# A change to a kernel

A Trainium2 kernel in raw Bass. Each change is traced through the code before it is run; then its result is given, and at the end why.

## The inputs

From the reference program:

~~~python
kernel_name = 'mk_conv_seq_d2_conv_nchw512_r4_c5bf84'
~~~

The reference program's inputs, by name, type and shape:

~~~text
x: float32 [8, 128, 32, 32]
L0_conv_ln1_g: float32 [128]
L0_conv_ln1_b: float32 [128]
L0_conv_in_w: float32 [384, 128]
L0_conv_in_b: float32 [384]
L0_conv_out_w: float32 [128, 128]
L0_conv_out_b: float32 [128]
L0_conv_ln2_g: float32 [128]
L0_conv_ln2_b: float32 [128]
L0_conv_fc1_w: float32 [256, 128]
L0_conv_fc1_b: float32 [256]
L0_conv_fc2_w: float32 [128, 256]
L0_conv_fc2_b: float32 [128]
L1_conv_wq: float32 [64, 128]
L1_conv_bq: float32 [64]
L1_conv_wk: float32 [64, 128]
L1_conv_bk: float32 [64]
L1_conv_wv: float32 [64, 128]
L1_conv_bv: float32 [64]
L1_conv_wo: float32 [128, 64]
L1_conv_bo: float32 [128]
~~~

## The kernel

This version passes the check below. Parts that the changes do not touch are left out, as marked.

~~~python
from contextlib import ExitStack
import concourse.bass as bass
from concourse import mybir
F32 = mybir.dt.float32
F32R = mybir.dt.float32r
BF16 = mybir.dt.bfloat16
ACT = mybir.ActivationFunctionType
ALU = mybir.AluOpType
AXIS_X = mybir.AxisListType.X
IMAGES, C, SIDE = 8, 128, 32
WIN = 8
KEYS = WIN * WIN
TOKENS = SIDE * SIDE
HALF = TOKENS // 2
WH = HALF // KEYS
PAIRS = WH // 2
HEADS, DH = 8, 16
QUADS = 4
HIDDEN = 256
E = 64
# ... lines 21 to 23 left out
Q_, K_, O_, F1_, F2_ = 0, 1, 2, 3, 5
class Loop:
    def __init__(self, eng, i):
        self.eng, self.i, self.kept = eng, i, {}
    def number(self, a, b):
        if isinstance(self.i, int):
            return a * self.i + b
        if (a, b) not in self.kept:
            self.kept[a, b] = self.eng.snap(self.i * a + b)
        return self.kept[a, b]
    def half(self, c):
        return Half(self, c)
# ... lines 36 to 38 left out
    def image(self, c, times=1):
        return self.number(times, times * (c + 1))
    def follows(self, c):
        return not isinstance(self.i, int) or self.i + c >= 0
class Half:
    tiles, cols, early = range(4), slice(0, HALF), False
    def __init__(self, loop, c):
        self.loop, self.c, self.par = loop, c, c % 2
    def n(self, back=0, times=1):
        return self.loop.number(2 * times, times * (self.c - back + 1))
    def of_parity(self, back=0, times=1):
# ... lines 50 to 55 stand in the diff
        self.part, self.early = part, part == 0
        self.tiles, self.cols = range(2 * part, 2 * part + 2), slice(part * HALF // 2, (part + 1) * HALF // 2)
    def n(self, back=0, times=1):
        return times * (2 * IMAGES - back + (0 if back else self.part))
def build(nc, x, ln1_g, ln1_b, in_w, in_b, out_w, out_b, ln2_g, ln2_b, fc1_w, fc1_b, fc2_w, fc2_b,
          wq, bq, wk, bk, wv, bv, wo, bo, out):
    ctx = ExitStack()
    with ctx:
        def sb(name, shape, dt=F32):
            return ctx.enter_context(nc.sbuf_tensor(name, shape, dt))
        def sem(name):
            return ctx.enter_context(nc.semaphore(name))
        def sems(name, n):
            return [sem(f"{name}{k}") for k in range(n)]
# ... lines 70 to 77 left out
        G1, B1, G2, B2, INB, OUTB, FC1B, FC2B, BO, BQ = 0, 1, 2, 3, 4, 7, 8, 10, 11, 12
        kv_bias = sb("kv_bias", [128, 2 * E])
        wT = sb("wT", [128, 10, C])
        w_full = sb("w_full", [128, 7, C])
        wh = sb("wh", [128, 7, C], F32R)
        wl = sb("wl", [128, 7, C], F32R)
        wv_cols = sb("wv_cols", [128, C])
# ... lines 85 to 87 left out
        head_a = sb("head_a", [128, 2])
        ident = sb("ident", [128, 128])
# ... lines 90 to 95 stand in the diff
        mv1 = sb("mv1", [128, 4, 2])
        rstd1 = sb("rstd1", [128, 4])
        xn_tok = sb("xn_tok", [128, 4, C])
        xn = sb("xn", [C, HALF])
        xn_h = sb("xn_h", [C, HALF], F32R)
        xn_l = sb("xn_l", [C, HALF], F32R)
        q_h = sb("q_h", [C, HALF], F32R)
        q_l = sb("q_l", [C, HALF], F32R)
        k_h = sb("k_h", [C, HALF], F32R)
        k_l = sb("k_l", [C, HALF], F32R)
        v_tok = sb("v_tok", [128, PAIRS, C])
        qd_h = sb("qd_h", [C, 2, QUADS, HALF], F32R)
        qd_l = sb("qd_l", [C, 2, QUADS, HALF], F32R)
        kd_h = sb("kd_h", [C, 2, WH, 2, KEYS], F32R)
        kd_l = sb("kd_l", [C, 2, WH, 2, KEYS], F32R)
# ... lines 111 to 141 left out
        p_score = bank("p_score")
        p_scoreT = bank("p_scoreT")
        p_attn = bank("p_attn")
# ... lines 145 to 151 stand in the diff
        ob_kept, w_scaled, w_high, w_ready = sem("ob_kept"), sem("w_scaled"), sem("w_high"), sem("w_ready")
        x_dma = sems("x_dma", 2)
        x_res_set = sem("x_res_set")
        xT_ready, ln1_stats, ln1_mv, ln1_var, ln1_rstd, xn_tok_set = (
            sem("xT_ready"), sem("ln1_stats"), sem("ln1_mv"), sem("ln1_var"), sem("ln1_rstd"), sem("xn_tok_set"))
        xnT_ready, xn_high, xn_low, xn_full = sem("xnT_ready"), sem("xn_high"), sem("xn_low"), sem("xn_full")
        q_ready, q_high, q_low, k_ready, k_high, k_low = (
            sem("q_ready"), sem("q_high"), sem("q_low"), sem("k_ready"), sem("k_high"), sem("k_low"))
        v_ready, v_kept = sem("v_ready"), sem("v_kept")
        q_high_dma, q_low_dma, v_dma = sem("q_high_dma"), sem("q_low_dma"), sem("v_dma")
        kd_high, kd_low = sems("kd_high", 2), sems("kd_low", 2)
        score_ready, max_ready, max_wide_ready = sems("score_ready", 4), sems("max_ready", 4), sems("max_wide_ready", 4)
        scoreT_ready, probs_ready = sems("scoreT_ready", 4), sems("probs_ready", 4)
        attn_ready, inv_ready, o_tok_ready = sems("attn_ready", 4), sems("inv_ready", 4), sems("o_tok_ready", 4)
        oT_ready, o_high, o_low, proj_ready, y1_ready = (
            sem("oT_ready"), sem("o_high"), sem("o_low"), sem("proj_ready"), sem("y1_ready"))
        yT_ready, ln2_stats, ln2_mv, ln2_var, ln2_rstd, yn_tok_set = (
            sem("yT_ready"), sem("ln2_stats"), sem("ln2_mv"), sem("ln2_var"), sem("ln2_rstd"), sem("yn_tok_set"))
        ynT_ready, yn_high, yn_low = sem("ynT_ready"), sem("yn_high"), sem("yn_low")
        fc1_ready, hid_high, hid_full, hid_low = sems("fc1_ready", 2), sems("hid_high", 2), sems("hid_full", 2), sems("hid_low", 2)
        fc2_ready, y2_ready, y2_high, y2_low = sem("fc2_ready"), sem("y2_ready"), sem("y2_high"), sem("y2_low")
        kv_ready, kv_kept = sem("kv_ready"), sem("kv_kept")
        kvT_ready, kvT_kept, bT_ready, bT_kept = sem("kvT_ready"), sem("kvT_kept"), sem("bT_ready"), sem("bT_kept")
        mT_ready, mT_kept, m_high, m_low, d_kept = sem("mT_ready"), sem("mT_kept"), sem("m_high"), sem("m_low"), sem("d_kept")
        fin_ready, fin_kept = sems("fin_ready", 2), sems("fin_kept", 2)
# ... lines 177 to 183 stand in the diff
            return half.rearrange("p (v win row c) -> p v win row c", v=2, win=4, row=WIN)[:, v]
        def in_rows(half, v):
# ... lines 186 to 191 stand in the diff
            step_even(first, more=True, c=False)
            step_odd(first, more=True, d=False)
# ... lines 194 to 202 left out
        def _(sp):
            def load(dst, src, done=w_dma):
                sp.dma_start(dst, src).then_inc(done, 16)
            def column(v, n=1):
                return v.rearrange("(n p) -> p n", n=n)
# ... lines 208 to 218 stand in the diff
            with nc.allow_non_contiguous_dma(reason="biases and gains, one element per partition"):
                load(col(B1), column(ln1_b), qkv_w_dma)
# ... lines 221 to 227 left out
            load(kv_rows[E:2 * E, :], wv)
            load(wo_rows[:, 0:E], wo)
# ... lines 230 to 241 stand in the diff
                    sp.wait_ge(scoreT_ready[PAIRS - 1], h.n(2))
                for j in range(QUADS):
                    head_pair = slice(32 * j, 32 * j + 32)
                    sp.dma_start(qd_h[head_pair, h.par, j, :].bitcast(F32), q_h[head_pair, :].bitcast(F32)
                                 ).then_inc(q_high_dma, 16)
                sp.wait_ge(q_low, h.n())
                for j in range(QUADS):
                    head_pair = slice(32 * j, 32 * j + 32)
                    sp.dma_start(qd_l[head_pair, h.par, j, :].bitcast(F32), q_l[head_pair, :].bitcast(F32)
                                 ).then_inc(q_low_dma, 16)
            def spread_v(h):
                sp.wait_ge(v_kept, h.n())
                if h.follows(2):
                    sp.wait_ge(attn_ready[PAIRS - 1], h.n(2))
                slot = vd[:, h.par].rearrange("row (p win) a d j -> row p win a (d j)", win=2)
                for a in range(2):
                    for win in range(2):
                        sp.dma_start(slot[64 * a:64 * a + 64, :, win, a, 0:KEYS],
                                     v_tok[64 * win:64 * win + 64, :, 64 * a:64 * a + 64]).then_inc(v_dma, 16)
            def store(loop, c):
                for half in range(2):
                    dst = out.rearrange("b c (h row) win -> b h c (row win)", h=2)[loop.number(1, c), half]
# ... lines 264 to 276 stand in the diff
            def step_odd(loop, more, d):
                if more:
# ... lines 279 to 283 left out
            def epilogue(loop):
                store(loop, 0)
                for half in range(2):
                    sp.wait_ge(out_dma[half], 16 * IMAGES)
            images(sp, prologue, step_even, step_odd, epilogue)
        @block.gpsimd
        def _(pool):
            pool.memset(ident[:], 0.0).then_inc(ident_set, 1)
# ... lines 292 to 295 left out
            pool.tensor_scalar(neg_ident[:], ident[:], -1.0, None, ALU.mult).then_inc(const_ready, 1)
# ... lines 297 to 306 stand in the diff
                pool.wait_ge(x_dma[h.par], h.of_parity(times=16))
                if h.follows(2):
# ... lines 309 to 315 stand in the diff
                pool.wait_ge(mv_set, h.n())
# ... lines 317 to 323 left out
            def k_low_block(h):
                if h.follows(2):
                    pool.wait_ge(scoreT_ready[PAIRS - 1], h.n(2))
                pool.wait_ge(k_low, h.n())
                waited()
                pool.tensor_scalar(kd_l[:, h.par, :, 0, :], k_l[:].bitcast(F32).rearrange("p (win k) -> p win k", k=KEYS),
                                   head_a[:, 0:1], None, ALU.mult).then_inc(kd_low[0], 1)
# ... lines 331 to 341 left out
            def rstd1_of(h):
# ... lines 343 to 367 stand in the diff
                    rstd2_of(Part(loop, 0))
                if with_c:
# ... lines 370 to 382 left out
        def _(pe):
            def three_passes(dst, blocks, moving):
# ... lines 385 to 387 left out
                    last = pe.matmul(dst, weight, moving_part, start=k == 0, stop=k == len(passes) - 1)
# ... lines 389 to 405 stand in the diff
                    pe.transpose(p_c[k // 4][:, C * (k % 4):C * (k % 4) + C], weight, ident[:])
                pe.transpose(p_c[1][:, 2 * C:3 * C], wo_rows[:], ident[:]).then_inc(wT_ready, 1)
            def load_biases():
                pe.wait_ge(wT_kept, 2)
                pe.wait_ge(bias_kept, 1)
                for k in range(2):
                    pe.matmul(p_d[:, 3 + k:4 + k], wT[:, 4 + k, :], col(B2), start=True, stop=True)
# ... lines 413 to 438 stand in the diff
                pe.wait_ge(q_low, h.n())
                for p in range(PAIRS):
                    last = pe.matmul(p_a[0][:, C * p:C * p + C], xn[:, C * p:C * p + C], wv_cols[:],
                                     start=True, stop=True)
                last.then_inc(v_ready, 1)
            def b_score(h, p):
                if p == 0:
                    pe.wait_ge(q_high_dma, h.n(times=16 * QUADS))
                    pe.wait_ge(kd_high[0], h.n())
                    pe.wait_ge(kd_high[1], h.n())
                    if h.follows(1):
                        pe.wait_ge(max_ready[PAIRS - 1], h.n(1))
                else:
                    pe.wait_ge(max_ready[p - 1], h.n())
                for j in range(QUADS):
                    for win, rows in ((1, 2 * KEYS), (0, KEYS)):
                        last = pe.matmul(p_score[0:rows, 2 * KEYS * j:2 * KEYS * (j + 1)],
                                         qd_h[:, h.par, j, 2 * KEYS * p:2 * KEYS * p + rows],
                                         kd_h[:, h.par, 2 * p + win], start=True, stop=True)
                last.then_inc(score_ready[p], 1)
            def b_scoreT(h, p):
                if p == 0:
                    pe.wait_ge(q_high_dma, h.n(times=16 * QUADS))
                    pe.wait_ge(kd_high[0], h.n())
                    pe.wait_ge(kd_high[1], h.n())
                    pe.wait_ge(q_low_dma, h.n(times=16 * QUADS))
                    pe.wait_ge(kd_low[0], h.n())
                    pe.wait_ge(kd_low[1], h.n())
                    if h.follows(1):
                        pe.wait_ge(probs_ready[PAIRS - 1], h.n(1))
# ... lines 469 to 554 left out
            def d_bT(loop, c):
                pe.wait_ge(kvT_kept, loop.image(c))
                pe.sem_inc(pe_waits, 1)
# ... lines 558 to 563 stand in the diff
                if half == 0:
# ... lines 565 to 572 left out
            def prologue(loop):
# ... lines 574 to 592 stand in the diff
                    c_transpose(c)
# ... lines 594 to 600 stand in the diff
                if with_tail:
                    c_fc2(tail)
                b_attn(b, 0)
                if with_c:
# ... lines 605 to 611 stand in the diff
                b_score(b, 3)
# ... lines 613 to 618 left out
                    d_bT(loop, -1)
# ... lines 620 to 625 stand in the diff
                    c_back(c)
# ... lines 627 to 634 left out
                if with_c:
                    c_fc1(c, 0)
# ... lines 637 to 642 stand in the diff
            def step_odd(loop, more, d):
                step(loop, loop.half(1), more, more, True, d, d, not more)
            def epilogue(loop):
# ... lines 646 to 667 left out
                pe.wait_ge(v_kept, 2 * IMAGES)
# ... lines 669 to 671 left out
        def _(act):
            def load_exp_table(h):
                if h.follows(1):
                    act.wait_ge(exp_table, h.n(1))
                act.activation(table_sink[:, 0:1], ident[:, 0:1], ACT.Exp).then_inc(exp_table, 1)
            def load_silu_table(h):
# ... lines 678 to 683 stand in the diff
                    act.wait_ge(q_ready, h.n(1))
                if h.follows(1):
                    act.wait_ge(v_ready, h.n(1))
                for dst, done in ((xn_h, xn_high), (xn, xn_full)):
                    for v in range(2):
                        last = act.activation(in_windows(dst[:], v), in_rows(p_a[1][:], v), ACT.Copy)
                    last.then_inc(done, 1)
            def a_q(h):
                act.wait_ge(q_ready, h.n())
                if h.follows(1):
                    act.wait_ge(q_high_dma, h.n(1, times=16 * QUADS))
                act.activation(q_h[:], p_a[0][:], ACT.Identity, bias=qkv_b[:, 0:1]).then_inc(q_high, 1)
            def a_k(h):
                act.wait_ge(k_ready, h.n())
                if h.follows(1):
                    act.wait_ge(kd_high[0], h.n(1))
                if h.follows(1):
                    act.wait_ge(kd_high[1], h.n(1))
                act.activation(k_h[:], p_a[1][:], ACT.Identity, bias=qkv_b[:, 1:2]).then_inc(k_high, 1)
            def a_k_block(h, a):
                if h.follows(2):
                    act.wait_ge(scoreT_ready[PAIRS - 1], h.n(2))
                act.wait_ge(k_high, h.n())
                act.activation(kd_h[:, h.par, :, a, :], k_h[:].bitcast(F32).rearrange("p (win k) -> p win k", k=KEYS),
                               ACT.Copy, scale=head_a[:, a:a + 1]).then_inc(kd_high[a], 1)
# ... lines 709 to 752 left out
            def d_out(loop, c, half):
                act.wait_ge(fin_ready[half], loop.image(c))
                if loop.follows(c - 1):
                    act.wait_ge(out_dma[half], loop.image(c - 1, times=16))
# ... lines 757 to 760 left out
            def prologue(loop):
# ... lines 762 to 768 stand in the diff
                a_k(a)
# ... lines 770 to 792 stand in the diff
                    c_o(Part(loop, 0))
# ... lines 794 to 824 left out
            images(act, prologue, step_even, step_odd, epilogue)
# ... lines 826 to 853 stand in the diff
            def head_columns():
                dve.wait_ge(ident_set, 2)
                heads = ident[:].rearrange("p (j a d) -> p a j d", j=QUADS, a=2)
# ... lines 857 to 872 stand in the diff
                    last = dve.bn_stats(stats[:, t, :], src[:, C * t:C * t + C])
                last.then_inc(stats_set, 1)
# ... lines 875 to 882 left out
            def normalise(h, dst, src, mv, rstd, rstd_set, done, read):
                dve.wait_ge(rstd_set, h.n())
                if h.follows(1):
                    dve.wait_ge(read, h.n(1))
                for t in h.tiles:
                    last = dve.tensor_scalar(dst[:, t, :], src[:, C * t:C * t + C], mv[:, t, 0:1], rstd[:, t:t + 1],
# ... lines 889 to 905 stand in the diff
                dve.wait_ge(q_high, h.n())
                if h.follows(1):
                    dve.wait_ge(q_low_dma, h.n(1, times=16 * QUADS))
                dve.scalar_tensor_tensor(q_l[:], p_a[0][:], qkv_b[:, 0:1], q_h[:].bitcast(F32),
                                         ALU.add, ALU.subtract).then_inc(q_low, 1)
            def a_k(h):
                dve.wait_ge(k_high, h.n())
                if h.follows(1):
                    dve.wait_ge(kd_low[0], h.n(1))
                if h.follows(1):
# ... lines 916 to 927 stand in the diff
                    if h.follows(1):
# ... lines 929 to 1014 left out
            def d_out_last(loop):
                dve.wait_ge(fin_ready[1], loop.image(0))
                dve.wait_ge(out_dma[1], loop.image(-1, times=16))
                for v in range(2):
                    last = dve.tensor_scalar(in_rows(out_sb[:, 1, :], v), in_windows(p_a[0][:], v), d_col[:, 0:1],
# ... lines 1020 to 1046 stand in the diff
                b_widen(b, 1)
# ... lines 1048 to 1065 stand in the diff
                    d_kvT(loop, -1)
                if with_c:
# ... lines 1068 to 1087 left out
                if with_last:
# ... lines 1089 to 1094 stand in the diff
            def step_odd(loop, more, d):
# ... lines 1096 to 1138 left out
~~~

## The check

Each version is built for the chip and then run in the instruction-level simulator with its race detector on. The run must end, and the outputs must be finite and agree with the reference within bounds. A version can fail by a data race, a semaphore race, a deadlock, NaN or inf, wrong values, a read of memory that it has not written, or a refusal by the build. The simulator fills memory that was never written with NaN and refuses most reads of bytes that still belong to an earlier tile.

## Change 1, to the kernel above

~~~diff
--- before.py
+++ after.py
@@ -50,6 +50,10 @@
         return self.loop.number(times, times * ((self.c - back) // 2 + 1))
     def follows(self, back):
         return not isinstance(self.loop.i, int) or 2 * self.loop.i + self.c - back >= 0
+    def first_image(self):
+        return not self.follows(2)
+    def second(self):
+        return self.follows(1) and not self.follows(2)
 class Part(Half):
     def __init__(self, loop, part):
         super().__init__(loop, 1)
@@ -90,6 +94,7 @@
         neg_ident = sb("neg_ident", [128, 128], BF16)
         minus_half = sb("minus_half", [128, 4])
         table_sink = sb("table_sink", [128, 3])
+        x_first = sb("x_first", [C, 2, HALF])
         x_in = sb("x_in", [C, 2, HALF])
         x_res = sb("x_res", [C, 2, HALF])
         stats1 = sb("stats1", [128, 4, 6])
@@ -145,7 +150,7 @@
         p_a = [bank("p_a0"), bank("p_a1")]
         p_c = [bank("p_c0"), bank("p_c1")]
         p_d = bank("p_d")
-        qkv_w_dma, w_dma = sem("qkv_w_dma"), sem("w_dma")
+        qkv_w_dma, w_dma, w_late_dma = sem("qkv_w_dma"), sem("w_dma"), sem("w_late_dma")
         ident_set, const_ready = sem("ident_set"), sem("const_ready")
         q_zero_set, v_const_set = sems("q_zero_set", 2), sem("v_const_set")
         wT_ready, wT_kept, bias_ready, bias_kept = sem("wT_ready"), sem("wT_kept"), sem("bias_ready"), sem("bias_kept")
@@ -177,7 +182,7 @@
         out_dma = sems("out_dma", 2)
         exp_table, silu_table = sem("exp_table"), sem("silu_table")
         pool_waits, pe_waits, dve_waits = sem("pool_waits"), sem("pe_waits"), sem("dve_waits")
-        QKV_W_LOADS, W_LOADS = 4, 17
+        QKV_W_LOADS, W_LOADS, W_LATE_LOADS = 4, 12, 5
         def col(k, n=1, rows=128):
             return cols[0:rows, k:k + n]
         def in_windows(half, v):
@@ -186,6 +191,10 @@
             return half.rearrange("p (v row win c) -> p v win row c", v=2, row=WIN, win=4)[:, v]
         def c_banks(h):
             return p_a if h.early else p_c
+        def x_of(h):
+            return (x_first if h.first_image() else x_in)[:, h.par, :]
+        def norm_banks(h):
+            return p_c if h.second() else p_a
         def images(eng, prologue, step_even, step_odd, epilogue):
             prologue(Loop(eng, 0))
             first, last = Loop(eng, 0), Loop(eng, IMAGES - 1)
@@ -208,11 +217,11 @@
             x_rows = x.rearrange("b c (h row) win -> b h c (row win)", h=2)
             def load_x(h):
                 src = x_rows[h.loop.number(1, h.c // 2), h.par]
-                if h.follows(2):
+                if h.follows(4):
                     sp.wait_ge(xT_ready, h.n(2))
-                if h.follows(2):
+                if h.follows(4):
                     sp.wait_ge(x_res_set, h.n(2))
-                sp.dma_start(x_in[:, h.par, :], src).then_inc(x_dma[h.par], 16)
+                sp.dma_start(x_of(h), src).then_inc(x_dma[h.par], 16)
             first = Loop(sp, 0)
             load_x(first.half(0))
             load(in_w_rows[:], in_w.rearrange("(n p) c -> p n c", n=3), qkv_w_dma)
@@ -230,12 +239,26 @@
             load(wo_rows[:, E:2 * E], wo)
             load(wq_rows[:], wq)
             with nc.allow_non_contiguous_dma(reason="biases and gains, one element per partition"):
-                for k, v, n in ((OUTB, out_b, 1), (G2, ln2_g, 1), (B2, ln2_b, 1), (FC1B, fc1_b, 2), (FC2B, fc2_b, 1),
-                                (BO, bo, 1)):
+                for k, v, n in ((OUTB, out_b, 1), (G2, ln2_g, 1), (B2, ln2_b, 1), (FC1B, fc1_b, 2)):
                     load(col(k, n), column(v, n))
-                load(col(BQ, rows=E), column(bq))
-            load(kv_bias[:, 0:E], bass.AP(bk.tensor, 0, [[0, 128], [1, E]]))
-            load(kv_bias[:, E:2 * E], bass.AP(bv.tensor, 0, [[0, 128], [1, E]]))
+            def load_late():
+                with nc.allow_non_contiguous_dma(reason="biases, one element per partition"):
+                    load(col(FC2B), column(fc2_b), w_late_dma)
+                    load(col(BO), column(bo), w_late_dma)
+                    load(col(BQ, rows=E), column(bq), w_late_dma)
+                load(kv_bias[:, 0:E], bass.AP(bk.tensor, 0, [[0, 128], [1, E]]), w_late_dma)
+                load(kv_bias[:, E:2 * E], bass.AP(bv.tensor, 0, [[0, 128], [1, E]]), w_late_dma)
+            def spread_first_q(h):
+                sp.wait_ge(q_high, h.n())
+                for j in range(2):
+                    head_pair = slice(32 * j, 32 * j + 32)
+                    sp.dma_start(qd_h[head_pair, h.par, j, :].bitcast(F32), q_h[head_pair, :].bitcast(F32)
+                                 ).then_inc(q_high_dma, 16)
+                sp.wait_ge(q_low, h.n())
+                for j in range(3):
+                    head_pair = slice(32 * j, 32 * j + 32)
+                    sp.dma_start(qd_l[head_pair, h.par, j, :].bitcast(F32), q_l[head_pair, :].bitcast(F32)
+                                 ).then_inc(q_low_dma, 16)
             def spread_q(h):
                 sp.wait_ge(q_high, h.n())
                 if h.follows(2):
@@ -264,13 +287,15 @@
                     sp.wait_ge(fin_kept[half], loop.image(c))
                     sp.dma_start(dst, out_sb[:, half, :]).then_inc(out_dma[half], 16)
             def prologue(loop):
+                load_x(loop.half(2))
                 sp.wait_ge(q_zero_set[0], 2)
-                spread_q(loop.half(0))
+                spread_first_q(loop.half(0))
                 sp.wait_ge(v_const_set, 5)
                 spread_v(loop.half(0))
+                load_late()
                 sp.wait_ge(q_zero_set[1], 2)
             def step_even(loop, more, c):
-                if more:
+                if more and c:
                     load_x(loop.half(2))
                 spread_q(loop.half(1))
                 spread_v(loop.half(1))
@@ -297,10 +322,9 @@
             pool.memset(minus_half[:], -0.5).then_inc(const_ready, 1)
             pool.memset(vd[:], 0.0).then_inc(v_const_set, 1)
             pool.wait_ge(v_const_set, 1)
-            for a in range(2):
-                for s in range(2):
+            def set_sum_columns(s):
+                for a in range(2):
                     pool.memset(vd[64 * a:64 * a + 64, s, :, a, DH, :], 1.0).then_inc(v_const_set, 1)
-            pool.wait_ge(v_const_set, 5)
             def waited():
                 pool.sem_inc(pool_waits, 1)
             def residual(h):
@@ -309,7 +333,7 @@
                     pool.wait_ge(y1_ready, h.n(2))
                 waited()
                 for v in range(2):
-                    last = pool.tensor_scalar(in_windows(x_res[:, h.par, :], v), in_rows(x_in[:, h.par, :], v),
+                    last = pool.tensor_scalar(in_windows(x_res[:, h.par, :], v), in_rows(x_of(h), v),
                                               out_b2[:, 0:1], None, ALU.add)
                 last.then_inc(x_res_set, 1)
             def rstd(h, mv, mv_set, var_set, out_, out_set, read):
@@ -343,25 +367,52 @@
                 rstd(h, mv1, ln1_mv, ln1_var, rstd1, ln1_rstd, xn_tok_set)
             def rstd2_of(h):
                 rstd(h, mv2, ln2_mv, ln2_var, rstd2, ln2_rstd, yn_tok_set)
+            def qkv_weights_low():
+                pool.wait_ge(w_high, 1)
+                pool.tensor_tensor(wl[:, 0:2], w_full[:, 0:2], wh[:, 0:2].bitcast(F32), ALU.subtract).then_inc(w_ready, 1)
+            def weights_low():
+                pool.wait_ge(w_high, 2)
+                pool.tensor_tensor(wl[:, 2:7], w_full[:, 2:7], wh[:, 2:7].bitcast(F32), ALU.subtract).then_inc(w_ready, 1)
+            def spread_first_q(h):
+                pool.wait_ge(q_zero_set[0], 2)
+                pool.wait_ge(q_high, h.n())
+                for j in range(2, QUADS):
+                    head_pair = slice(32 * j, 32 * j + 32)
+                    pool.dma_start(qd_h[head_pair, h.par, j, :].bitcast(F32), q_h[head_pair, :].bitcast(F32)
+                                   ).then_inc(q_high_dma, 16)
+                pool.wait_ge(q_low, h.n())
+                head_pair = slice(32 * (QUADS - 1), 32 * QUADS)
+                pool.dma_start(qd_l[head_pair, h.par, QUADS - 1, :].bitcast(F32), q_l[head_pair, :].bitcast(F32)
+                               ).then_inc(q_low_dma, 16)
             def prologue(loop):
                 rstd1_of(loop.half(0))
+                qkv_weights_low()
+                pool.wait_ge(w_ready, 1)
+                set_sum_columns(0)
+                set_sum_columns(1)
+                pool.wait_ge(v_const_set, 5)
+                rstd1_of(loop.half(1))
+                spread_first_q(loop.half(0))
                 pool.memset(qd_h[:, 1].bitcast(F32), 0.0).then_inc(q_zero_set[1], 1)
                 pool.memset(qd_l[:, 1].bitcast(F32), 0.0).then_inc(q_zero_set[1], 1)
-                k_low_block(loop.half(0))
-                rstd1_of(loop.half(1))
-                pool.wait_ge(ob_kept, 1)
-                residual(loop.half(0))
             def step(loop, b, with_a, with_next, with_c, with_tail, with_last=False):
                 a, next_a, c, tail = loop.half(b.c + 1), loop.half(b.c + 2), loop.half(b.c - 1), loop.half(b.c - 2)
                 if with_tail:
                     y2_low_part(tail)
                 if with_c:
                     rstd2_of(c)
+                if with_c and not with_tail:
+                    residual(b)
+                if with_a and with_c:
+                    residual(a)
                 if with_a:
-                    residual(a)
                     k_low_block(a)
                 if with_next:
                     rstd1_of(next_a)
+                if not with_c:
+                    weights_low()
+                    pool.wait_ge(ob_kept, 1)
+                    residual(b)
                 if with_c:
                     hidden_low(c, 0)
                 if with_last:
@@ -389,17 +440,20 @@
                 return last
             def weights(b):
                 return wh[:, b, :], wl[:, b, :]
-            def load_qkv_weights():
+            def load_qkv_weights(other):
                 pe.wait_ge(qkv_w_dma, 16 * QKV_W_LOADS)
                 for k in range(3):
                     last = pe.transpose(p_score[:, C * k:C * k + C], in_w_rows[:, k, :], ident[:])
                 last.then_inc(wT_ready, 1)
+                a_transpose(other)
                 pe.wait_ge(wT_kept, 1)
                 for k in range(3):
                     last = pe.matmul(p_d[:, k:k + 1], wT[:, k, :], col(B1), start=True, stop=True)
                 last.then_inc(bias_ready, 1)
             def load_weights():
                 pe.wait_ge(w_dma, 16 * W_LOADS)
+                pe.wait_ge(xn_tok_set, 2)
+                pe.wait_ge(xn_full, 2)
                 blocks = [out_w_rows[:]] + [fc1_rows[:, k, :] for k in range(2)] + \
                          [fc2_rows[:, 0:C], fc2_rows[:, C:2 * C]] + [kv_rows[:]]
                 for k, weight in enumerate(blocks):
@@ -413,26 +467,31 @@
                 pe.matmul(p_d[:, 8:9], wT[:, 3, :], qkv_b[:, 2:3], start=True, stop=True).then_inc(bias_ready, 1)
             def a_transpose(h):
                 pe.wait_ge(x_dma[h.par], h.of_parity(times=16))
-                if h.follows(1):
+                if h.follows(2):
                     pe.wait_ge(v_kept, h.n(1))
                 for t in range(4):
-                    last = pe.transpose(p_a[0][:, C * t:C * t + C], x_in[:, h.par, C * t:C * t + C], ident[:])
+                    last = pe.transpose(norm_banks(h)[0][:, C * t:C * t + C], x_of(h)[:, C * t:C * t + C], ident[:])
                 last.then_inc(xT_ready, 1)
             def a_back(h):
                 pe.wait_ge(xn_tok_set, h.n())
-                if h.follows(1):
+                if h.follows(2):
                     pe.wait_ge(k_high, h.n(1))
-                if h.follows(1):
+                if h.follows(2):
                     pe.wait_ge(k_low, h.n(1))
                 for t in range(4):
-                    last = pe.transpose(p_a[1][:, C * t:C * t + C], xn_tok[:, t, :], ident[:])
+                    last = pe.transpose(norm_banks(h)[1][:, C * t:C * t + C], xn_tok[:, t, :], ident[:])
                 last.then_inc(xnT_ready, 1)
             def a_q(h):
                 pe.wait_ge(xn_high, h.n())
                 pe.wait_ge(xn_low, h.n())
+                if h.second():
+                    pe.wait_ge(v_kept, h.n(1))
                 three_passes(p_a[0][:], [weights(Q_)], [(xn_h[:], xn_l[:])]).then_inc(q_ready, 1)
             def a_k(h):
                 pe.wait_ge(xn_full, h.n())
+                if h.second():
+                    pe.wait_ge(k_high, h.n(1))
+                    pe.wait_ge(k_low, h.n(1))
                 three_passes(p_a[1][:], [weights(K_)], [(xn_h[:], xn_l[:])]).then_inc(k_ready, 1)
             def a_v(h):
                 pe.wait_ge(q_high, h.n())
@@ -558,6 +617,8 @@
                 pe.matmul(p_d[0:E, 0:C], kvT[:], wT[:, 9, :], start=True, stop=True).then_inc(bT_ready, 1)
             def d_mT(loop, c):
                 pe.wait_ge(bT_kept, loop.image(c))
+                if not loop.follows(c - 1):
+                    pe.wait_ge(w_late_dma, 16 * W_LATE_LOADS)
                 pe.matmul(p_d[:, 0:C], wq_rows[:], bT[:], start=True, stop=True)
                 pe.matmul(p_d[:, C:C + 1], bT[:], col(BQ, rows=E), start=True, stop=True).then_inc(mT_ready, 1)
             def d_final(loop, c, half, dst):
@@ -574,19 +635,19 @@
                 a = loop.half(0)
                 pe.wait_ge(ident_set, 2)
                 a_transpose(a)
-                load_qkv_weights()
+                load_qkv_weights(loop.half(1))
                 a_back(a)
                 pe.wait_ge(w_ready, 1)
                 a_q(a)
                 a_k(a)
+                a_back(loop.half(1))
                 a_v(a)
-                load_weights()
-                a_transpose(loop.half(1))
-                load_biases()
                 pe.wait_ge(const_ready, 4)
             def step(loop, b, with_a, with_next, with_c, with_tail, with_d, with_last=False):
                 a, next_a, c, tail = loop.half(b.c + 1), loop.half(b.c + 2), loop.half(b.c - 1), loop.half(b.c - 2)
                 b_score(b, 0)
+                if not with_c:
+                    a_q(a)
                 if with_a and with_c:
                     a_back(a)
                 if with_c:
@@ -594,7 +655,7 @@
                 b_score(b, 1)
                 b_scoreT(b, 0)
                 if not with_c:
-                    a_back(a)
+                    a_k(a)
                 if with_c:
                     c_project(c)
                 b_score(b, 2)
@@ -605,7 +666,7 @@
                     c_yT(c)
                 if with_tail:
                     c_kv(tail)
-                if with_a:
+                if with_a and with_c:
                     a_q(a)
                     a_k(a)
                 b_scoreT(b, 1)
@@ -620,6 +681,8 @@
                 b_scoreT(b, 2)
                 if with_d:
                     d_mT(loop, -1)
+                if not with_c:
+                    load_weights()
                 if with_next:
                     a_transpose(next_a)
                 if with_c:
@@ -637,6 +700,8 @@
                     c_fc1(c, 1)
                 if with_d:
                     d_final(loop, -1, 1, p_d)
+                if not with_c:
+                    load_biases()
                 b_attn(b, 3)
             def step_even(loop, more, c):
                 step(loop, loop.half(0), True, more, c, c, False)
@@ -678,6 +743,38 @@
                 if h.follows(1):
                     act.wait_ge(silu_table, h.n(1))
                 act.activation(table_sink[:, 1:2], ident[:, 0:1], ACT.Silu).then_inc(silu_table, 1)
+            def load_qkv_weights():
+                act.wait_ge(wT_ready, 1)
+                act.activation(wT[:, 0:3, :], p_score[:, 0:3 * C], ACT.Copy).then_inc(wT_kept, 1)
+                act.wait_ge(wT_kept, 1)
+                act.activation(w_full[:, Q_:K_ + 1, :], wT[:, 0:2, :], ACT.Copy, scale=col(G1)).then_inc(w_scaled, 1)
+                act.activation(wv_cols[:].rearrange("p (a d j) -> p a d j", a=2, d=DH),
+                               wT[:, 2, :].rearrange("p (j a d) -> p a d j", j=QUADS, a=2), ACT.Copy, scale=col(G1))
+                act.wait_ge(w_scaled, 1)
+                act.activation(wh[:, 0:2], w_full[:, 0:2], ACT.Copy).then_inc(w_high, 1)
+            def load_weights():
+                act.wait_ge(wT_ready, 2)
+                act.activation(wT[:, 3:7, :], p_c[0][:], ACT.Copy)
+                act.activation(wT[:, 7:10, :], p_c[1][:, 0:3 * C], ACT.Copy).then_inc(wT_kept, 1)
+                act.wait_ge(wT_kept, 2)
+                act.activation(w_full[:, O_, :], wT[:, 3, :], ACT.Copy)
+                act.activation(w_full[:, F1_:F1_ + 2, :], wT[:, 4:6, :], ACT.Copy, scale=col(G2))
+                act.activation(w_full[:, F2_:F2_ + 2, :], wT[:, 6:8, :], ACT.Copy).then_inc(w_scaled, 1)
+                act.wait_ge(w_scaled, 2)
+                act.activation(wh[:, 2:7], w_full[:, 2:7], ACT.Copy).then_inc(w_high, 1)
+            def first_xn(h):
+                act.wait_ge(xnT_ready, h.n())
+                if h.follows(1):
+                    act.wait_ge(q_ready, h.n(1))
+                if h.follows(1):
+                    act.wait_ge(v_ready, h.n(1))
+                for v in range(2):
+                    last = act.activation(in_windows(xn_h[:], v), in_rows(norm_banks(h)[1][:], v), ACT.Copy)
+                last.then_inc(xn_high, 1)
+                act.wait_ge(xn_low, h.n())
+                for v in range(2):
+                    last = act.activation(in_windows(xn[:], v), in_rows(norm_banks(h)[1][:], v), ACT.Copy)
+                last.then_inc(xn_full, 1)
             def a_xn(h):
                 act.wait_ge(xnT_ready, h.n())
                 if h.follows(1):
@@ -762,7 +859,10 @@
                 a = loop.half(0)
                 act.wait_ge(ident_set, 2)
                 act.activation(table_sink[:, 2:3], ident[:, 0:1], ACT.Exp)
-                a_xn(a)
+                act.activation(qd_l[:, 0], ident[:, 0:1].unsqueeze(2).to_broadcast([128, QUADS, HALF]), ACT.Copy, scale=0.0
+                               ).then_inc(q_zero_set[0], 1)
+                load_qkv_weights()
+                first_xn(a)
                 act.wait_ge(const_ready, 4)
                 act.wait_ge(bias_kept, 1)
                 a_q(a)
@@ -770,23 +870,32 @@
                 a_k_block(a, 0)
                 a_k_block(a, 1)
                 a_v(a)
+                first_xn(loop.half(1))
             def step(loop, b, with_a, with_next, with_c, with_tail, with_d, with_last=False):
                 a, next_a, c, tail = loop.half(b.c + 1), loop.half(b.c + 2), loop.half(b.c - 1), loop.half(b.c - 2)
                 load_exp_table(b)
-                if with_a:
+                if with_a and with_c:
                     a_xn(a)
+                if not with_c:
+                    a_q(a)
                 b_exp(b, 0)
+                if not with_c:
+                    a_k(a)
+                    a_k_block(a, 0)
                 b_widen(b, 2)
                 if with_tail:
                     c_y2(tail)
-                if with_a:
+                if with_a and with_c:
                     a_q(a)
                     a_k(a)
                 b_exp(b, 1)
+                if with_a and with_c:
+                    a_k_block(a, 0)
                 if with_a:
-                    a_k_block(a, 0)
                     a_v(a)
                 b_exp(b, 2)
+                if not with_c:
+                    load_weights()
                 if with_c:
                     c_yn(c)
                 if with_last:
@@ -826,28 +935,11 @@
         @block.vector
         def _(dve):
             dve.memset(qd_h[:, 0].bitcast(F32), 0.0).then_inc(q_zero_set[0], 1)
-            dve.memset(qd_l[:, 0].bitcast(F32), 0.0).then_inc(q_zero_set[0], 1)
-            def load_qkv_weights():
-                dve.wait_ge(wT_ready, 1)
-                dve.tensor_copy(wT[:, 0:3, :], p_score[:, 0:3 * C]).then_inc(wT_kept, 1)
-                dve.wait_ge(wT_kept, 1)
-                dve.tensor_scalar(w_full[:, Q_:K_ + 1, :], wT[:, 0:2, :], col(G1), None, ALU.mult)
-                dve.tensor_scalar(wv_cols[:].rearrange("p (a d j) -> p a d j", a=2, d=DH),
-                                  wT[:, 2, :].rearrange("p (j a d) -> p a d j", j=QUADS, a=2), col(G1), None, ALU.mult
-                                  ).then_inc(w_scaled, 1)
-                dve.wait_ge(w_scaled, 1)
-                dve.tensor_copy(wh[:, 0:2], w_full[:, 0:2]).then_inc(w_high, 1)
-                dve.wait_ge(w_high, 1)
-                dve.tensor_tensor(wl[:, 0:2], w_full[:, 0:2], wh[:, 0:2].bitcast(F32), ALU.subtract
-                                  ).then_inc(w_ready, 1)
             def load_qkv_biases():
                 dve.wait_ge(bias_ready, 1)
                 dve.tensor_tensor(qkv_b[:], p_d[:, 0:3], col(INB, 3), ALU.add).then_inc(bias_kept, 1)
-            def load_weights():
-                dve.wait_ge(wT_ready, 2)
-                dve.tensor_copy(wT[:, 3:7, :], p_c[0][:])
-                dve.tensor_copy(wT[:, 7:10, :], p_c[1][:, 0:3 * C]).then_inc(wT_kept, 1)
             def load_biases():
+                dve.wait_ge(w_late_dma, 16 * W_LATE_LOADS)
                 dve.wait_ge(bias_ready, 2)
                 dve.tensor_tensor(fc1_b2[:], p_d[:, 3:5], col(FC1B, 2), ALU.add)
                 dve.tensor_tensor(out_b2[:], p_d[:, 8:9], col(OUTB), ALU.add).then_inc(ob_kept, 1)
@@ -857,16 +949,6 @@
                 for a in range(2):
                     dve.tensor_reduce(head_a[:, a:a + 1], heads[:, a], mybir.AxisListType.XY, ALU.add
                                       ).then_inc(const_ready, 1)
-            def split_weights():
-                dve.wait_ge(wT_kept, 2)
-                dve.tensor_copy(w_full[:, O_, :], wT[:, 3, :])
-                dve.tensor_scalar(w_full[:, F1_:F1_ + 2, :], wT[:, 4:6, :], col(G2), None, ALU.mult)
-                dve.tensor_copy(w_full[:, F2_:F2_ + 2, :], wT[:, 6:8, :]).then_inc(w_scaled, 1)
-                dve.wait_ge(w_scaled, 2)
-                dve.tensor_copy(wh[:, 2:7], w_full[:, 2:7]).then_inc(w_high, 1)
-                dve.wait_ge(w_high, 2)
-                dve.tensor_tensor(wl[:, 2:7], w_full[:, 2:7], wh[:, 2:7].bitcast(F32), ALU.subtract
-                                  ).then_inc(w_ready, 1)
             def statistics(h, src, ready, stats, stats_set):
                 dve.wait_ge(ready, h.n())
                 for t in h.tiles:
@@ -889,17 +971,17 @@
                                              ALU.subtract, ALU.mult)
                 last.then_inc(done, 1)
             def a_stats(h):
-                statistics(h, p_a[0], xT_ready, stats1, ln1_stats)
+                statistics(h, norm_banks(h)[0], xT_ready, stats1, ln1_stats)
             def a_aggregate(h):
                 aggregate(h, stats1, ln1_stats, mv1, ln1_mv, xn_tok_set)
             def a_norm(h):
-                normalise(h, xn_tok, p_a[0], mv1, rstd1, ln1_rstd, xn_tok_set, xnT_ready)
+                normalise(h, xn_tok, norm_banks(h)[0], mv1, rstd1, ln1_rstd, xn_tok_set, xnT_ready)
             def a_xn(h):
-                dve.wait_ge(xn_full, h.n())
+                dve.wait_ge(xn_high if h.first_image() else xn_full, h.n())
                 if h.follows(1):
                     dve.wait_ge(k_ready, h.n(1))
                 for v in range(2):
-                    last = dve.tensor_tensor(in_windows(xn_l[:], v), in_rows(p_a[1][:], v),
+                    last = dve.tensor_tensor(in_windows(xn_l[:], v), in_rows(norm_banks(h)[1][:], v),
                                              in_windows(xn_h[:].bitcast(F32), v), ALU.subtract)
                 last.then_inc(xn_low, 1)
             def a_q(h):
@@ -916,12 +998,12 @@
                     dve.wait_ge(kd_low[1], h.n(1))
                 dve.scalar_tensor_tensor(k_l[:], p_a[1][:], qkv_b[:, 1:2], k_h[:].bitcast(F32),
                                          ALU.add, ALU.subtract).then_inc(k_low, 1)
-            def a_k_low_block(h):
+            def a_k_low_block(h, a=1):
                 if h.follows(2):
                     dve.wait_ge(scoreT_ready[PAIRS - 1], h.n(2))
                 dve.wait_ge(k_low, h.n())
-                dve.tensor_scalar(kd_l[:, h.par, :, 1, :], k_l[:].bitcast(F32).rearrange("p (win k) -> p win k", k=KEYS),
-                                  head_a[:, 1:2], None, ALU.mult).then_inc(kd_low[1], 1)
+                dve.tensor_scalar(kd_l[:, h.par, :, a, :], k_l[:].bitcast(F32).rearrange("p (win k) -> p win k", k=KEYS),
+                                  head_a[:, a:a + 1], None, ALU.mult).then_inc(kd_low[a], 1)
             def b_max(h, p):
                 dve.wait_ge(score_ready[p], h.n())
                 if p < 2:
@@ -1020,27 +1102,27 @@
                                              None, ALU.add)
                 last.then_inc(fin_kept[1], 1)
             def prologue(loop):
-                a = loop.half(0)
+                a, other = loop.half(0), loop.half(1)
+                head_columns()
                 a_stats(a)
                 a_aggregate(a)
-                load_qkv_weights()
                 a_norm(a)
+                a_stats(other)
+                a_aggregate(other)
                 load_qkv_biases()
-                head_columns()
                 a_xn(a)
+                a_norm(other)
                 a_q(a)
                 a_k(a)
-                a_k_low_block(a)
-                load_weights()
-                a_stats(loop.half(1))
-                a_aggregate(loop.half(1))
-                load_biases()
+                a_k_low_block(a, 0)
+                a_k_low_block(a, 1)
+                a_xn(other)
             def step(loop, b, with_a, with_next, with_c, with_tail, with_d, with_last=False):
                 a, next_a, c, tail = loop.half(b.c + 1), loop.half(b.c + 2), loop.half(b.c - 1), loop.half(b.c - 2)
                 b_max(b, 0)
                 b_widen(b, 0)
                 if not with_c:
-                    a_norm(a)
+                    a_q(a)
                 if with_c:
                     c_o(c)
                 b_max(b, 1)
@@ -1048,18 +1130,16 @@
                 if with_c:
                     c_y1(c)
                 b_max(b, 2)
-                if with_a:
+                if with_a and with_c:
                     a_xn(a)
                 if with_tail:
                     c_y2(tail)
                 b_norm(b, 0)
-                if not with_c:
-                    split_weights()
                 if with_c:
                     c_stats(c)
                 if with_tail:
                     c_kv(tail)
-                if with_a:
+                if with_a and with_c:
                     a_q(a)
                 b_max(b, 3)
                 if with_d:
@@ -1089,6 +1169,8 @@
                     c_y1(Part(loop, 0))
                 if with_next:
                     a_norm(next_a)
+                if not with_c:
+                    load_biases()
                 b_norm(b, 3)
             def step_even(loop, more, c):
                 step(loop, loop.half(0), True, more, c, c, False)
~~~

### Trace

1. The diff, in order.
 - `first_image`, `second`: compile-time predicates; `x_first` [128, 2, 512] fp32, 4 KiB per partition.
 - `w_late_dma` takes 5 of the 17 weight loads.
 - `x_of`, `norm_banks`: image 0 uses `x_first`; half 1 uses `p_c` in place of `p_a`.
 - `load_x`: `follows(2)` becomes `follows(4)` on both waits; SP prologue gains `load_x(loop.half(2))`; `step_even` loads only if `more and c`.
 - `spread_first_q`: split over SP and Pool.
 - Pool: low weight parts, sum columns, moved residuals.
 - PE: half 1's transposes and weights moved.
 - ACT: weight copies, `qd_l` zeroing, `first_xn`, half 1's Q and K moved.
 - DVE: weight copies dropped, both halves normalised early, `a_k_low_block` takes `a`.

2. Counts of weight loads. QKV stays 4. `FC2B`, `BO`, `BQ` and the two `kv_bias` loads make 5, so 17 - 5 = 12. Consumers: `load_biases` on DVE waits `w_late_dma` at 80, and `d_mT` has a wait for it under `if not loop.follows(c - 1)`, before reading `col(BQ)`. PE's bias products use `col(B2)`, still under `w_dma`. The counts agree.

3. Do `x_first` and `x_in` agree between writer and reader? Halves 0 and 1 of Loop 0 have c - 2 < 0, so `x_of` gives `x_first` to the load, the transpose and the residual. Halves 2 and 3 give `x_in`. A register loop returns True from `follows`, so `x_in`. The first reuse of `x_in[:, 0]` is half 4, where `follows(4)` holds and the waits are `xT_ready >= 3` and `x_res_set >= 3`, half 2's readers. The data buffers are safe.

4. Zeroing of half 0's Q blocks. DVE zeroes `qd_h[:, 0]`, ACT writes `qd_l[:, 0]` as ident column times 0.0, each adding one to `q_zero_set[0]`; SP and Pool both wait for 2. ACT waits `ident_set` 2 first, so the source is finite. SP issues 2 + 3 DMAs and Pool 2 + 1: four per semaphore, 64 each, as `16 * QUADS` asks. Half 1's `q_h` rewrite waits `q_high_dma` 64, and `q_l` waits `q_low_dma` 64, so half 1's increments cannot mix in.

5. PSUM of half 1. `a_transpose(other)` writes `p_c[0]` and `a_back` writes `p_c[1]`. PE's `load_weights` then overwrites both after `xn_tok_set >= 2` and `xn_full >= 2`. ACT's `first_xn` raises `xn_full` after waiting `xn_low`, so DVE's read of `p_c[1]` is also done. Half 1's `a_q` goes to `p_a[0]` after `v_kept >= 1`; `a_k` to `p_a[1]` after `k_high` and `k_low` 1. Could ACT and DVE read `p_c[1]` together? DVE starts on `xn_high`; ACT's second read waits `xn_low`. Closed.

6. Does the prologue cycle? PE transposes half 0, the QKV weights and half 1. ACT makes `wT`, `w_full`, `wh`; Pool makes `wl` after `w_high` 1. DVE does both statistics, then biases after `bias_ready` 1, which needs only ACT's `wT_kept`. `a_xn(a)` needs `xn_high` 1; `a_norm(other)` needs `xnT_ready` 1 and Pool's second rstd, whose input `ln1_mv` was already issued. PE's `a_back` of half 1 follows `a_k` and needs only that. ACT's second `first_xn` needs `v_ready` 1, issued next by PE. No cycle appears.

7. Step 0. ACT's `load_weights` waits `wT_ready` 2, given by PE after `b_scoreT(b, 2)`. PE's biases precede `b_attn(b, 3)`; DVE's `load_biases` precedes `b_norm(b, 3)`. Pool's `weights_low` comes after half 1's `k_low_block`, and PE needs no `wl[:, 2:7]` before it. Residuals run half 0 in step 0, halves 1 and 2 in step 1, so `x_res_set` keeps its order. No stall is seen on the printed lines.

8. The moved `load_x(loop.half(2))` has c = 2, par = 0, i = 0. `h.follows(4)` is 0 + 2 - 4 >= 0, False, so both `sp.wait_ge` lines vanish. The destination `x_in[:, 0]` is distinct from `x_first[:, 0]`, so no data conflict. What of the semaphore? `.then_inc(x_dma[h.par], 16)` is `x_dma[0]`, the one that half 0's load also increments.

9. PE's consumer is `pe.wait_ge(x_dma[h.par], h.of_parity(times=16))`. For half 0, of_parity gives 16 * (0 // 2 + 1) = 16; for half 2, 32. SP issues half 0's load first, then weight loads, then at the prologue's first line half 2's load, ahead of `sp.wait_ge(q_zero_set[0], 2)`. The printed lines between hold only DMA starts; lines 221 to 227 are left out, and the printed diff moves no wait into them. So two DMAs on `x_dma[0]` may be in flight together.

10. Is the wait for 16 then tied to half 0? Issue order on SP is not completion order. The Trainium skill's DMA page says that completion is not FIFO per issuing engine, that a semaphore counts each participating engine's last descriptor, and that two DMAs in flight on one semaphore can let the lower wait pass before the first has landed. Engines of half 2 can fill the missing counts, so `x_dma[0] >= 16` can be met with part of `x_first[:, 0]` unwritten. Formerly `xT_ready >= 1` stood before half 2's load; that removed edge tied the 16 to half 0.

11. Does half 3 repeat it on `x_dma[1]`? `step_odd` loads when `more`, in lines left out, and also without waits since 3 - 4 < 0. SP has by then gone through half 0's and half 1's spreads, whose `q_high >= 2` implies half 1's transpose was read. That parity is ordered.

12. Weighing: the data addresses, banks and counts close; the shared `x_dma[0]` does not. Its fault needs no particular timing to be an unordered pair of increments against PE's wait, and it is met at the first transpose. The expected first failure is a semaphore race there; a pass would need an ordering of half 0's load before half 2's in lines not printed.

Verdict before the run: it fails with a semaphore race (chance of passing: 14 in 100).

### Result

The version failed with a semaphore race.

~~~text
SemaphoreRace: SP (I-70) increments semaphore 116:x_dma0 from 16 to 32 and is not ordered after PE (I-465)'s wait for it >= 16, which can be met by SP (I-52) (incremented it to 16) and also by this update: on hardware the wait may pass after either.
~~~

## Trying a fix

Step 10 found it: I-52 is half 0's load (0 to 16), I-70 the prologue's half 2 load (16 to 32), and I-465 PE's wait for 16. SP must see `x_dma[0]` reach 16 before I-70; this also covers Pool's later residual wait.

~~~diff
--- before.py
+++ after.py
@@ -288,4 +288,5 @@
                     sp.dma_start(dst, out_sb[:, half, :]).then_inc(out_dma[half], 16)
             def prologue(loop):
+                sp.wait_ge(x_dma[0], 16)
                 load_x(loop.half(2))
                 sp.wait_ge(q_zero_set[0], 2)
~~~

The increment to 32 now comes after the whole increment counted by the waits for 16, on PE and on Pool, so neither wait can borrow from it. Half 0's load is issued earlier on SP and waits for nothing, so no cycle arises. Counts and space are unchanged. The remaining risk is a second fault among the moved weight, residual and half 1 steps, some of whose waits rest on left-out lines. Chance of passing: 77 in 100.

The patched version stopped with an error in the simulator.

~~~text
RuntimeError: Attempt to update semaphore #137 q_high_dma in software dma but it must start at 0 and instead its value is 16
~~~

### A second try, on top of the first

The first fault is gone; another one that it hid now shows. Semaphore 137, `q_high_dma`, stands at 16 when the software DMA of Pool's `spread_first_q` is to increment it, and such a DMA needs it to start at 0. SP issues its pieces for j = 0 and 1 on that semaphore after the same `q_high`, so one of them has added 16. Change 1's Pool copies with `.then_inc(q_high_dma, 16)` set this off. Its j = 3 copy on `q_low_dma` makes the same slip beside SP's three. A repair can use copies without software descriptors, while each semaphore still reaches 64. Separate Pool semaphores would alter every `16 * QUADS` wait. ACT can issue the same copies in hardware, as SP does: 2 + 2 and 3 + 1 pieces still make 64, and the split stays.

~~~diff
--- before.py
+++ after.py
@@ -375,15 +375,4 @@
                 pool.wait_ge(w_high, 2)
                 pool.tensor_tensor(wl[:, 2:7], w_full[:, 2:7], wh[:, 2:7].bitcast(F32), ALU.subtract).then_inc(w_ready, 1)
-            def spread_first_q(h):
-                pool.wait_ge(q_zero_set[0], 2)
-                pool.wait_ge(q_high, h.n())
-                for j in range(2, QUADS):
-                    head_pair = slice(32 * j, 32 * j + 32)
-                    pool.dma_start(qd_h[head_pair, h.par, j, :].bitcast(F32), q_h[head_pair, :].bitcast(F32)
-                                   ).then_inc(q_high_dma, 16)
-                pool.wait_ge(q_low, h.n())
-                head_pair = slice(32 * (QUADS - 1), 32 * QUADS)
-                pool.dma_start(qd_l[head_pair, h.par, QUADS - 1, :].bitcast(F32), q_l[head_pair, :].bitcast(F32)
-                               ).then_inc(q_low_dma, 16)
             def prologue(loop):
                 rstd1_of(loop.half(0))
@@ -394,5 +383,4 @@
                 pool.wait_ge(v_const_set, 5)
                 rstd1_of(loop.half(1))
-                spread_first_q(loop.half(0))
                 pool.memset(qd_h[:, 1].bitcast(F32), 0.0).then_inc(q_zero_set[1], 1)
                 pool.memset(qd_l[:, 1].bitcast(F32), 0.0).then_inc(q_zero_set[1], 1)
@@ -764,4 +752,15 @@
                 act.wait_ge(w_scaled, 2)
                 act.activation(wh[:, 2:7], w_full[:, 2:7], ACT.Copy).then_inc(w_high, 1)
+            def spread_first_q(h):
+                act.wait_ge(q_zero_set[0], 2)
+                act.wait_ge(q_high, h.n())
+                for j in range(2, QUADS):
+                    head_pair = slice(32 * j, 32 * j + 32)
+                    act.dma_start(qd_h[head_pair, h.par, j, :].bitcast(F32), q_h[head_pair, :].bitcast(F32)
+                                  ).then_inc(q_high_dma, 16)
+                act.wait_ge(q_low, h.n())
+                head_pair = slice(32 * (QUADS - 1), 32 * QUADS)
+                act.dma_start(qd_l[head_pair, h.par, QUADS - 1, :].bitcast(F32), q_l[head_pair, :].bitcast(F32)
+                              ).then_inc(q_low_dma, 16)
             def first_xn(h):
                 act.wait_ge(xnT_ready, h.n())
@@ -872,4 +871,5 @@
                 a_k_block(a, 1)
                 a_v(a)
+                spread_first_q(a)
                 first_xn(loop.half(1))
             def step(loop, b, with_a, with_next, with_c, with_tail, with_d, with_last=False):
~~~

No software DMA is left on either semaphore, and both still gain 64 for half 0. ACT waits for both zeroings, `q_high` and DVE's `q_low`, none of which needs ACT's later `first_xn` of half 1, so no cycle appears. The next writes of `q_h` and `q_l` still wait for 64. The risks are two hardware queues sharing a semaphore, and a fault in the moved prologue that the stopped run had not reached. Chance of passing: 77 in 100.

The patched version passed the check.

The run confirms that both reported faults are gone (simulator only, not a chip). SP and ACT may share `q_high_dma` and `q_low_dma` there. The patch cures both. It gives up Pool's issue of three copies and the overlap of the loads of halves 0 and 2. ACT's new wait for DVE's `q_low` adds no order before half 1's `first_xn`: that step already waits for `v_ready` >= 1, which PE raises after its own wait for `q_low` >= 1. The first patch was run alone and stopped at the second fault; the second was not run without it. A semaphore of its own for the early load would be another repair of the first fault.

## Why change 1 failed

An increment that a wait did not count is safe when it is ordered after the wait, or after the increments that the wait counted. Before the change, half 2's load waited for `xT_ready` >= 1, which PE raises after its own x_dma wait, and for `x_res_set` >= 1. The `x_first` buffer made both needless for the data, but they also protected the count. The Trainium skill's DMA page gives the chip's side: engines finish independently, and two DMAs in flight on one semaphore can fill 16 before the first has landed. A chip could therefore transpose stale bytes (not run).

The second fault has another rule, given by its message: a semaphore that a software DMA updates must start at 0. The Trainium skill's DMA page says the same of a DMA semaphore at its first DMA use, and says that DMAs issued from GpSimd are software DMAs while those from SP and ACT are hardware ones. Before the change all pieces of `q_high_dma` and `q_low_dma` came from SP, so the rule did not come into play.

The trace in hindsight. Steps 8 to 10 reach the first reported pair, with the right counts 16 and 32. Step 9 leans on left-out lines between the two loads; the message settles that no ordering stood there.

Step 4 has the right totals, 64 on each semaphore, but misses the second fault: it adds SP's and Pool's DMAs without asking whether a software DMA may join a semaphore that SP has already raised. The first run's race stood in front of it.

Step 6 is false twice. It says `bias_ready` 1 "needs only ACT's `wT_kept`", but `a_transpose(other)` stands before that wait on PE and also needs half 1's `x_dma[1]` at 16. It says half 1's `a_back` "needs only that" after `a_k`, but it waits for `xn_tok_set` >= 2. Neither makes a cycle on the printed lines.

Step 11 leans on left-out lines of `step_odd` and looks at PE alone. Pool's `residual` of half 1 also waits for `x_dma[1]` >= 16, in step 1. If half 3's load follows `q_high` >= 2 as the step says, it comes after PE's wait for that 16, and so after the increment that both waits count. That is enough for Pool too, and the patched version passed with this parity unchanged.

Step 2's wait in `d_mT` is emitted only if image 0's call is traced with an integer `i`, since `follows` returns True for a register; the loop lines that decide it are left out.

To carry over. When a change gives an early DMA its own buffer and drops the waits before it, check whether its completion semaphore is still shared with a load whose lower count another engine awaits. A new buffer separates the data but not the counts. When a change moves DMAs to Pool, check also that nothing has raised their semaphore before Pool's first DMA on it: the right total is not enough.
